# A change to a kernel

A Trainium2 kernel in raw Bass. Each change is traced through the code before it is run; then its result is given, and at the end why.

## The inputs

From the reference program:

~~~python
kernel_name = 'mk_gps_d2_gnn_r16_a771d1'
~~~

The reference program's inputs, by name, type and shape:

~~~text
x: float32 [625, 1024]
src: int32 [20000]
dst: int32 [20000]
edge_type_8: int32 [20000]
L0_gnn_weight: float32 [8, 1024, 1024]
L0_gnn_root: float32 [1024, 1024]
L0_gnn_bias: float32 [1024]
L0_gnn_w_gate: float32 [2048, 1024]
L0_gnn_b_gate: float32 [1024]
L0_mix_Wq: float32 [1024, 1024]
L0_mix_bq: float32 [1024]
L0_mix_Wk: float32 [1024, 1024]
L0_mix_bk: float32 [1024]
L0_mix_Wv: float32 [1024, 1024]
L0_mix_bv: float32 [1024]
L0_mix_Wo: float32 [1024, 1024]
L0_mix_bo: float32 [1024]
L0_ffn_q_nw: float32 [255, 1024]
L0_ffn_q_nb: float32 [255]
L0_ffn_q_w1: float32 [256, 1024, 16]
L0_ffn_q_b1: float32 [256, 16]
L0_ffn_q_w2: float32 [256, 16, 1024]
L0_ffn_q_b2: float32 [256, 1024]
L0_ffn_k_nw: float32 [255, 1024]
L0_ffn_k_nb: float32 [255]
L0_ffn_k_w1: float32 [256, 1024, 16]
L0_ffn_k_b1: float32 [256, 16]
L0_ffn_k_w2: float32 [256, 16, 1024]
L0_ffn_k_b2: float32 [256, 1024]
L0_ffn_v_nw: float32 [255, 1024]
L0_ffn_v_nb: float32 [255]
L0_ffn_v_w1: float32 [256, 1024, 16]
L0_ffn_v_b1: float32 [256, 16]
L0_ffn_v_w2: float32 [256, 16, 1024]
L0_ffn_v_b2: float32 [256, 1024]
L0_ffn_f_nw: float32 [255, 1024]
L0_ffn_f_nb: float32 [255]
L0_ffn_f_w1: float32 [256, 1024, 16]
L0_ffn_f_b1: float32 [256, 16]
L0_ffn_f_w2: float32 [256, 16, 1024]
L0_ffn_f_b2: float32 [256, 1024]
L1_gnn_W: float32 [1024, 1024]
L1_gnn_b: float32 [1024]
L1_mix_Wq: float32 [1024, 1024]
L1_mix_bq: float32 [1024]
L1_mix_Wk: float32 [1024, 1024]
L1_mix_bk: float32 [1024]
L1_mix_Wv: float32 [1024, 1024]
L1_mix_bv: float32 [1024]
L1_mix_Wo: float32 [1024, 1024]
L1_mix_bo: float32 [1024]
L1_ffn_index_b: int32 [128]
L1_ffn_index_t: int32 [128]
L1_ffn_sw1: float32 [512, 1024]
L1_ffn_sb1: float32 [512]
L1_ffn_sw2: float32 [512, 1024]
L1_ffn_sb2: float32 [512]
L1_ffn_sw3: float32 [1024, 512]
L1_ffn_sb3: float32 [1024]
L1_ffn_s_ln_g: float32 [512]
L1_ffn_s_ln_b: float32 [512]
L1_ffn_sg_w: float32 [1, 1024]
L1_ffn_sg_b: float32 [1]
L1_ffn_eg_w: float32 [8, 1024]
L1_ffn_eg_b: float32 [8]
L1_ffn_exp_bias: float32 [8]
L1_ffn_ew1: float32 [8, 512, 1024]
L1_ffn_eb1: float32 [8, 512]
L1_ffn_ew2: float32 [8, 512, 1024]
L1_ffn_eb2: float32 [8, 512]
L1_ffn_ew3: float32 [8, 1024, 512]
L1_ffn_eb3: float32 [8, 1024]
L1_ffn_sel_ln_g: float32 [512]
L1_ffn_sel_ln_b: float32 [512]
~~~

## The kernel

This version passes the check below. Parts that the changes do not touch are left out, as marked.

~~~python
from contextlib import ExitStack
import concourse.bass as bass
from concourse import mybir
F32 = mybir.dt.float32
F32R = mybir.dt.float32r
F16 = mybir.dt.float16
I32 = mybir.dt.int32
U32 = mybir.dt.uint32
ALU = mybir.AluOpType
ACT = mybir.ActivationFunctionType
AX = mybir.AxisListType
N = 625
NT = 5
TP = 628
TH = 314
D = 1024
KD = 8
NE = 20000
EJ = 160
# ... lines 20 to 25 stand in the diff
    for t in ts:
        if t is None:
            continue
        if isinstance(t, list):
            yield from flat(t)
        else:
            yield t
class Lane:
    def __init__(self, sem, soft=False):
        self.sem, self.n, self.steps, self.passed, self.soft = sem, 0, [], {}, soft
    def wait(self, *tickets):
        for sem, v in flat(tickets):
            k = id(sem)
            if self.passed.get(k, 0) < v:
                self.passed[k] = v
                self.steps.append(lambda e, s=sem, v=v: e.wait_ge(s, v))
    def do(self, fn, *tickets):
        self.wait(*tickets)
        self.n += 1
        self.steps.append(lambda e: fn(e).then_inc(self.sem, 1))
        return (self.sem, self.n)
    def quiet(self, fn, *tickets):
        self.wait(*tickets)
        self.steps.append(fn)
    def dma(self, slot, out, in_, *tickets):
        before, sem, ticket = slot.next(self)
        self.wait(before, *tickets)
        self.steps.append(lambda e: e.dma_start(out, in_).then_inc(sem, 16))
        return ticket
    def rows(self, slot, pair, few, *tickets):
        before, sem, ticket = slot.next(self)
# ... lines 57 to 68 left out
        self.steps.append((lambda e: fit(e, (32, 48, 64))) if few else lambda e: start(e, None))
# ... lines 70 to 73 left out
    def scatter(self, slot, dst, idx, src, last, *tickets, few=None):
        return self.rows(slot, lambda r: (dst, bass.IndirectOffsetOnAxis(idx[:r], 0), src[:r], None, last), few,
                         *tickets)
    def run(self, e):
        for s in self.steps:
            s(e)
class Chain:
# ... lines 81 to 89 left out
    def queue(self):
        for lane in self.lanes:
            lane.wait(self.ready)
            lane.steps.append(lambda e, lane=lane: self.run(e, lane))
    def run(self, e, lane):
        v = self.value[id(lane)] = e.value_load(self.flag, min_val=0, max_val=1)
        with e.If(v > 0):
# ... lines 97 to 99 left out
            for times, steps in self.parts:
                ns, nd = len(steps), sum(d for _, _, d in steps)
                if times == 1:
                    self.steps(e, lane, steps, base, 16 * dmas, 0)
                else:
                    with e.Fori(0, times) as i:
                        self.steps(e, lane, steps, i * ns + base, i * (16 * nd) + 16 * dmas, i)
# ... lines 107 to 110 left out
    def steps(self, e, lane, steps, base, dmas, i):
        d = 0
        for k, (l, fn, is_dma) in enumerate(steps):
# ... lines 114 to 122 left out
class Region:
    def __init__(self, nc, ctx, name, words):
        with nc.sbuf_tensor(name, [128, words], F32) as f:
            pass
# ... lines 127 to 129 left out
class Carve:
    def __init__(self, mem, start, end):
        self.mem, self.at, self.end = mem, start, end
    def both(self, words):
        at = slice(self.at, self.at + words)
        self.at += words
        assert self.at <= self.end
        return self.mem.f[:, at], self.mem.r[:, at]
    def __call__(self, words, dt=F32):
        f, r = self.both(words)
        return r if dt is F32R else f if dt is F32 else f.bitcast(dt)
# ... lines 141 to 149 left out
        before = (c.sem, c.n) if c.n else None
# ... lines 151 to 169 left out
def tt(L, out, a, b, op, *w):
    return L.do(lambda e: e.tensor_tensor(out, a, b, op), *w)
def ts(L, out, a, s1, op0, *w, s2=None, op1=None):
    if op1 is None:
        return L.do(lambda e: e.tensor_scalar(out, a, s1, None, op0=op0), *w)
    return L.do(lambda e: e.tensor_scalar(out, a, s1, s2, op0=op0, op1=op1), *w)
def stt(L, out, a, s, b, op0, op1, *w):
    return L.do(lambda e: e.scalar_tensor_tensor(out, a, s, b, op0=op0, op1=op1), *w)
def cpy(L, out, a, *w):
    return L.do(lambda e: e.tensor_copy(out, a), *w)
# ... lines 180 to 183 left out
def red(L, out, a, op, *w):
    return L.do(lambda e: e.tensor_reduce(out, a, axis=AX.X, op=op), *w)
# ... lines 186 to 199 left out
class Kernel:
    def __init__(self, nc, ctx, I, out, upto):
        self.nc, self.ctx, self.I, self.out, self.upto = nc, ctx, I, out, upto
        sem = lambda n: ctx.enter_context(nc.semaphore(n))
        self.V, self.A, self.T, self.P, self.S = [Lane(sem("count_" + n), n == "gpsimd") for n in
                                                  ("vector", "scalar", "tensor", "gpsimd", "sync")]
        self.sem = sem
        self.lanes = [self.V, self.A, self.T, self.P, self.S]
# ... lines 208 to 212 left out
        self.X = sb("X", 10048)
        self.Y = sb("Y", 10240)
        self.G = sb("G", 14336)
        self.C = sb("C", 2200)
        self.ps = ctx.enter_context(nc.psum_tensor("ps", [128, 8, 512], F32))
# ... lines 218 to 229 left out
    def const(self, words, dt=F32):
        c = Carve(self.C, self.cpos, 2200)
# ... lines 232 to 234 left out
    def mark(self, name):
        pass
# ... lines 237 to 240 left out
    def lend(self, raws, *free):
        self.lent += raws
        self.spare += [(x, list(free), self.slot()) for x in raws]
# ... lines 244 to 248 left out
    def load(self):
# ... lines 250 to 263 left out
        self.inload.append((s, raw, slot, self.S.dma(slot, raw, self.chunks[i], free), spare))
        return True
    def split(self):
# ... lines 267 to 277 left out
        v = [tt(self.V, lo[:, :n], raw[:, :n], hi[:, :n], ALU.subtract, a)]
        if self.share:
            v.append(tt(self.P, lo[:, n:], raw[:, n:], hi[:, n:], ALU.subtract, a))
        self.inring.append((hi, lo, v, s))
        if any(raw is x for x in self.lent):
            self.spare.append((raw, v, slot))
        return True
    def prep(self, n):
        while self.load():
            pass
# ... lines 288 to 292 left out
    def consts(self):
        V, P = self.V, self.P
        m = Carve(self.G, 6880, 8192)
        it, row, col, s0 = m(128, I32), m(640, I32), m(1, I32), self.Y[:16, 0:1024].bitcast(I32)
        self.ident = self.const(128)
        self.tri = self.const(64, F16)
        self.ones16 = self.const(64, F16)
        self.iota = self.const(320, F16)
# ... lines 301 to 315 left out
        cpy(P, self.iota, row, q)
        cpy(P, self.iotap, col, r)
# ... lines 318 to 322 left out
        pads = self.pads(self.X, mset(P, self.zero, 0.0))
# ... lines 324 to 326 left out
        ts(P, self.valid, self.tok1, float(N), ALU.is_le, w, pads)
        def rest():
            s1 = P.do(lambda e: e.iota(s0, [[8, 2], [1, 8], [0, 64]], base=0, channel_multiplier=-1), (P.sem, P.n))
            self.ready = ts(P, self.sel[:16, :], s0, 0.0, ALU.is_equal, s1)
        return rest
# ... lines 332 to 339 left out
    def newton(self, r, v, eps, tmp, *w):
        V = self.V
        a = stt(V, tmp, v, eps, r, ALU.add, ALU.mult, *w)
        a = stt(V, tmp, tmp, -0.5, r, ALU.mult, ALU.mult, a)
        return stt(V, r, tmp, 1.5, r, ALU.add, ALU.mult, a)
    def root(self, mv, M, w):
        return act(self.A, mv[:M, 2:3], mv[:M, 1:2], ACT.Sqrt, w, bias=self.eps[:M, :])
    def norm_scale(self, mv, w):
        V = self.V
# ... lines 349 to 351 left out
        return stt(V, q[2], q[0], -1.0, q[3], ALU.mult, ALU.mult, a)
# ... lines 353 to 357 left out
    def split_T(self, src, M, t, hi, lo, *w, banks=(5, 6, 7)):
# ... lines 359 to 361 left out
        for q in range(2):
# ... lines 363 to 369 left out
            c = (slice(None), slice(4 * q, 4 * q + 4), slice(t * 128, t * 128 + M))
            a = acopy(self.A, hi[c], p, pe)
            v = tt(self.V, lo[c], p, hi[c], ALU.subtract, a)
# ... lines 373 to 382 left out
        for _, fn in now:
# ... lines 384 to 442 left out
    def bcast(self, dst, src, slot, *w):
        return self.S.dma(slot, dst, src.partition_broadcast(128), *w)
# ... lines 445 to 448 left out
    def input_tiles(self, XN, S0, st, mvs, rest):
        V, A, P, S, G = self.V, self.A, self.P, self.S, self.G
        xh, xl = self.xk(self.X)
        x = [self.Y[:, 5160 + t * D:5160 + (t + 1) * D] for t in range(4)] + [G[:, 0:D]]
        xn = [G[:, (1 + t) * D:(2 + t) * D] for t in range(NT)]
        ld, nw, self.xw, self.s0w, self.xnw = [], [None] * NT, [None] * NT, [], []
        for t in range(NT):
            ld.append(S.dma(self.slot(), x[t][:ROWS[t], :], self.I["x"][t * 128:t * 128 + ROWS[t], :]))
# ... lines 457 to 472 left out
        def put(t):
            M = ROWS[t]
            r = slice(t * 128, t * 128 + M)
# ... lines 476 to 484 left out
        rest()
# ... lines 486 to 495 left out
    def gnn0(self, xready, S1, S1w, XN, mixdone, post):
        V, A, P, T, S, I = self.V, self.A, self.P, self.T, self.S, self.I
        Y, G = self.Y, self.G
# ... lines 499 to 639 left out
        def evgate(h, t, p, pe):
# ... lines 641 to 646 left out
            L = V if h and t == NT - 1 else P
# ... lines 648 to 669 left out
    def transpose_A(self, Aa, aw, stg):
        V, A, P, T = self.V, self.A, self.P, self.T
# ... lines 672 to 683 left out
        sl = [self.slot() for _ in range(4)]
# ... lines 685 to 705 left out
        V, T = self.V, self.T
# ... lines 707 to 734 left out
    def route(self, dec, dw, R, keep, ml, m, *w, spans=((0, NT),)):
        V, T = self.V, self.T
# ... lines 737 to 741 left out
        rank, top, leaf = m(5), self.const(1), m(5)
# ... lines 743 to 781 left out
        R.update(many=many, manyw=manyw, leaf=leafi.bitcast(U32), liw=liw, leafi=leafi, top=top, topw=topw)
# ... lines 783 to 800 left out
        L = Ls.rearrange("p (g l) -> p g l", g=16)
        Lw = tt(V, L, self.iota[:, 1:257].rearrange("p (g l) -> p g l", g=16),
                lc.unsqueeze(2).to_broadcast([128, 16, 16]), ALU.is_equal, b)
        R.update(idx=idx.bitcast(U32), iw=iw, L=L, Lw=Lw)
        yield
    def leaves(self, trees, rows, rowsw, xg, z, m, mh, mb, gelu, free, bfree, piece, begin=()):
        V, A, P, T, S = self.V, self.A, self.P, self.T, self.S
# ... lines 808 to 827 left out
        def fetch(i):
            R, g = trees[i // 16][1], i % 16
# ... lines 830 to 854 left out
        def first(i):
            j, k, g = i % 2, i // 16, i % 16
            R = trees[k][1]
# ... lines 858 to 892 left out
        def second(i):
            j, g = i % 2, i % 16
            _, R, out, outw = trees[i // 16]
# ... lines 896 to 937 left out
        V = self.V
        top, flag, ready = routes[0]["top"], self.const(1, I32), [R["topw"] for R in routes]
        for R in routes[1:]:
            ready = tt(V, top, top, R["top"], ALU.max, ready)
        return flag, ts(V, flag, top, 128.0, ALU.is_gt, ready)
    def many_tokens(self, trees, flag, ready, rows, gelu, m, m5, m1, *w):
        V, A, P, T = self.V, self.A, self.P, self.T
# ... lines 945 to 953 left out
        I = self.I
        ps = self.ps
# ... lines 956 to 968 left out
        for name, R, out, _ in trees:
# ... lines 970 to 972 left out
        V, A, T, I, ps = self.V, self.A, self.T, self.I, self.ps
# ... lines 974 to 1021 left out
        V, A = self.V, self.A
# ... lines 1023 to 1034 left out
    def prep_rows(self, tree, hi, lo, stg, free, done):
        P, S, T = self.P, self.S, self.T
        name, R, src, srcw = tree
# ... lines 1038 to 1050 left out
    def attention(self, v, kw, qw, XF, xfw, YD, yt, free, unit, X1, x1d, XY, x1y):
        V, A, P, T, S = self.V, self.A, self.P, self.T, self.S
        X, Y, G = self.X, self.Y, self.G
        qh, ql = self.xk(Y)
        kh, kl = self.xk(G)
        name, R, src, srcw = v
# ... lines 1057 to 1066 left out
        for t in range(NT):
            M = ROWS[t]
            d = S.dma(self.slot(), vlf[t][:M, :], src[t * 128:t * 128 + M, :], srcw, free)
            g = P.gather(self.slot(), vhf[t][:M, :], self.I[name + "b2"], R["leaf"][:M, t:t + 1], 255, R["liw"],
# ... lines 1071 to 1075 left out
        def value(t):
            M = ROWS[t]
            b = acopy(A, vh[t][:M, :], vlf[t][:M, :], vd[t])
            vw.append(tt(V, vl[t][:M, :], vlf[t][:M, :], vh[t][:M, :], ALU.subtract, b))
        pw, rw = [None] * NT, [None] * NT
        pfree = [free] * 3
        def scores(t):
# ... lines 1083 to 1085 left out
            c = slice(t * 128, t * 128 + M)
            for k in range(KD):
                for th in range(2):
                    o = self.ps[:M, b0 + th, 0:TH]
                    r = slice(th * TH, th * TH + TH)
                    mm(T, o, qh[:, k, c], kh[:, k, r], k == 0, False)
                    mm(T, o, qh[:, k, c], kl[:, k, r], False, False)
                for th in range(2):
                    r = slice(th * TH, th * TH + TH)
# ... lines 1095 to 1099 left out
            a = red(V, q(0), p0, ALU.max, pe, free)
            b = red(V, q(1), p1, ALU.max)
# ... lines 1102 to 1112 left out
        def flip(t):
            M = ROWS[t]
            c = slice(t * 128, t * 128 + M)
# ... lines 1116 to 1124 left out
            d = tt(V, ql[:, 0:4, c], p, qh[:, 0:4, c], ALU.subtract, a)
            e = tt(V, ql[:113, 4, c], p4, qh[:113, 4, c], ALU.subtract, b)
# ... lines 1127 to 1131 left out
        def values(t):
            M = ROWS[t]
            i = t % 3
            r0 = slice(t * 128, t * 128 + M)
            d = S.dma(self.slot(), yn[i][:M, :], XF[r0, :], xfw, dead[4], yfree[i])
            T.wait(self.bank[4], self.bank[5], vw, ptw[t])
            cs = slice(t * 128, t * 128 + M)
            for c in range(2):
                for j in range(NT):
                    K = ROWS[j]
                    o = self.ps[:M, 4 + c, :]
                    x = slice(c * 512, c * 512 + 512)
# ... lines 1144 to 1147 left out
            a = stt(V, y3, self.ps[:M, 4:6, :], mx[:M, t, 3:4], y3, ALU.mult, ALU.add, pe, d, rw[t])
            self.bank[4] = self.bank[5] = a
            yw[t] = a
            st = self.store(A, self.slot(), YD[r0, :], yn[i][:M, :], a)
            self.ydw.append(st)
        def add(t):
            M = ROWS[t]
            r0 = slice(t * 128, t * 128 + M)
            d = S.dma(self.slot(), xb[:M, :], X1[r0, :], x1d, pfree, self.xyw[-1:])
            b = tt(P, xb[:M, :], xb[:M, :], yn[t % 3][:M, :], ALU.add, yw[t], d)
            self.xyw.append(self.store(P, self.slot(), XY[r0, :], xb[:M, :], b))
# ... lines 1159 to 1189 left out
    def gnn1(self, xready, x2, S2, aw, free, after):
        V, A, P, T, S, I = self.V, self.A, self.P, self.T, self.S, self.I
        G, Y = self.G, self.Y
        xh, xl = self.xk(self.X)
        at = [G.r[:, i * 3140:(i + 1) * 3140].rearrange("p (s c) -> p s c", s=NT) for i in range(2)]
        hh = [Y.r[:, i * 2560:(i + 1) * 2560].rearrange("p (t c) -> p t c", t=NT) for i in range(2)]
# ... lines 1196 to 1204 left out
        def evh(h, t, p, pe):
# ... lines 1206 to 1212 left out
            hw[t] = stt(V, hh[1][:M, t, :], x, dv[:M, t:t + 1], hh[0][:M, t, :], ALU.mult, ALU.subtract, b)
            tfree[i] = hw[t]
            return a
        def aggregate(h):
            nonlocal read
            c = slice(h * 512, (h + 1) * 512)
            for t in range(NT):
# ... lines 1220 to 1223 left out
                for j in range(NT):
                    K = ROWS[j]
                    cs = slice(t * 128, t * 128 + M)
# ... lines 1227 to 1229 left out
                a = stt(V, x2[t][:M, c], o, dv[:M, t:t + 1], x2[t][:M, c], ALU.mult, ALU.add, pe)
# ... lines 1231 to 1239 left out
    def norm512(self, x, M, st, mv, g, b, *w):
        V, A = self.V, self.A
# ... lines 1242 to 1245 left out
        yield
        a = recip(V, q(3), q(2), a)
        a = self.newton(q(3), q(1), 1e-5, q(2), a)
        a = stt(V, q(2), q(0), -1.0, q(3), ALU.mult, ALU.mult, a)
        a = act(A, x, x, ACT.Identity, a, bias=q(2), scale=q(3))
        yield
        a = tt(V, x, x, g, ALU.mult, a)
        yield tt(self.P, x, x, b, ALU.add, a)
    def moe_index(self, m, *w):
        V, P, T, S, I = self.V, self.P, self.T, self.S, self.I
        ii, f = self.const(2, I32), self.const(8)
        eq, lt = m(128), m(128)
        gi, si = self.const(1, I32), self.const(1, I32)
        sl = [self.slot() for _ in range(2)]
        d = [S.dma(sl[0], ii[:, 0:1], I["ib"], *w), S.dma(sl[1], ii[:, 1:2], I["it"], *w)]
        q = lambda i: f[:, i:i + 1]
        a = cpy(V, f[:, 0:2], ii, d, (V.sem, V.n))
# ... lines 1263 to 1266 left out
        c = stt(V, q(1), q(3), float(N), q(1), ALU.mult, ALU.add, c)
        d = ts(V, q(3), q(1), 0.0, ALU.is_ge, c)
        d = tt(V, q(2), q(2), q(3), ALU.mult, d)
        d = ts(V, q(3), q(1), float(N) - 1, ALU.is_le, d)
        d = tt(V, q(2), q(2), q(3), ALU.mult, d)
        e = ts(V, q(4), q(1), 0.0, ALU.max, d, s2=float(N) - 1, op1=ALU.min)
        g = cpy(V, gi, q(4), e)
        g6 = ts(V, q(6), q(2), -100000.0, ALU.mult, g, s2=100000.0, op1=ALU.add)
        g7 = tt(V, q(7), q(6), q(1), ALU.add, g6)
        yield
        T.wait(g7, self.bank[7])
        pe = tr(T, self.ps[:, 7, 0:128], q(7).to_broadcast([128, 128]), self.ident, report=True)
# ... lines 1279 to 1282 left out
        k = red(V, q(5), eq, ALU.max, k)
# ... lines 1284 to 1286 left out
        self.moe = gi.bitcast(U32), g, si.bitcast(U32), k
        yield
    def ffn1(self, x3, xw, X3, x3d, XN3, xn3d, out, free):
        V, A, P, T, S, I = self.V, self.A, self.P, self.T, self.S, self.I
        xh, xl = self.xk(self.X)
        SO = self.dram("SO", [N, D])
        m = Carve(self.Y, 0, 10240)
# ... lines 1294 to 1301 left out
        ti = m(1, I32)
        f = m(8)
        mv, st = [m(4) for _ in range(3)], [m(6) for _ in range(3)]
        m2 = Carve(self.G, 5120, 14336)
# ... lines 1306 to 1313 left out
        lent = [self.Y[:, at + i * 2048:at + (i + 1) * 2048] for i in range(2)] + [self.G[:, m2.at - 2048:m2.at]]
# ... lines 1315 to 1318 left out
        gwd = S.dma(self.slot(), gwf, I["f1gw"], free)
# ... lines 1320 to 1325 left out
        def gates():
# ... lines 1327 to 1336 left out
            c = red(V, q(0), oh, ALU.max, b)
            c = ts(V, oh, oh, q(0), ALU.is_lt, c, s2=100.0, op1=ALU.mult)
            c = tt(V, oh, oh, i8, ALU.add, c)
            c = red(V, q(0), oh, ALU.min, c)
            sel["ti"] = cpy(V, ti, q(0), c)
# ... lines 1342 to 1344 left out
            c = red(V, q(1), es, ALU.add, c)
# ... lines 1346 to 1359 left out
        def ev2(h, t, p, pe):
# ... lines 1361 to 1370 left out
            def flip():
# ... lines 1372 to 1377 left out
                cs = slice(t * 128, t * 128 + M)
                d = acopy(A, sth[:, :, cs], pp, pe, free)
                self.bank[7] = tt(V, stl[:, :, cs], pp, sth[:, :, cs], ALU.subtract, d)
# ... lines 1381 to 1388 left out
        def ev3(h, t, p, pe):
# ... lines 1390 to 1393 left out
            c = slice(h * 512, (h + 1) * 512)
            r = slice(t * 128, t * 128 + M)
# ... lines 1396 to 1398 left out
            sfree[i] = self.store(S, soft[i], SO[r, c], sog[i][:M, :], a)
            sfree[j] = self.store(S, soft[j], out[r, c], sog[j][:M, :], b)
# ... lines 1401 to 1405 left out
        def expert(e, which, acc):
            b = 5 + self.turn % 2
            self.turn += 1
            for g in range(2):
                wh, wl, v, s = self.pop()
                T.wait(v, self.bank[b], sel["xm"])
                for kk in range(4):
                    k = g * 4 + kk
                    n = slice(kk * 512, (kk + 1) * 512)
# ... lines 1415 to 1421 left out
            else:
                mw[which] = stt(V, acc, self.ps[:, b, :], oh[:, e:e + 1], acc, ALU.mult, ALU.add, pe, mw[which])
            self.bank[b] = mw[which]
        def after(g, t):
            if (g, t) == (1, 0):
                f3 = gwf.rearrange("p (k n) -> p k n", k=KD)
                a = acopy(A, gw[:, :, 0, :], f3, gwd)
                sel["gw"] = tt(V, gw[:, :, 1, :], f3, gw[:, :, 0, :], ALU.subtract, a)
# ... lines 1430 to 1443 left out
        sl = [self.slot() for _ in range(5)]
        tiu = ti.bitcast(U32)
        g1 = P.gather(sl[0], osel[:, 0:512], I["eb1"], tiu, 7, sel["ti"], sel["xmread"])
        g2 = P.gather(sl[1], osel[:, 512:1024], I["eb2"], tiu, 7, sel["ti"], sel["xmread"])
# ... lines 1448 to 1451 left out
        self.lend([self.X[:, i * 2048:(i + 1) * 2048] for i in range(4)], xdead)
# ... lines 1453 to 1466 left out
        zw = list(self.norm512(h1, 128, st[2], mv[2], eg, eb, a, bw["eg"], bw["eb"]))
        def flip():
# ... lines 1469 to 1474 left out
            sel["z"] = self.bank[7] = tt(V, zt[1], pp, zt[0], ALU.subtract, d)
# ... lines 1476 to 1481 left out
        tail = Carve(self.Y, 0, 7584)
        e3, sr, xr = tail(D), tail(D), tail(D)
        dead = (T.sem, T.n)
        ge = P.gather(sl[2], e3, I["eb3"], tiu, 7, dead)
        ow = [b, b]
        for e in range(8):
            if e == 2:
                gs_ = P.gather(sl[3], sr, SO, gi, N - 1, sod, dead)
                gx_ = P.gather(sl[4], xr, X3, gi, N - 1, x3d, dead)
            if e == 4:
                a = stt(V, xr, sr, q(3), xr, ALU.mult, ALU.add, gs_, gx_, sel["w"])
                a = stt(V, xr, e3, q(4), xr, ALU.mult, ALU.add, ge, a)
                ohw = ts(V, oh, oh, q(4), ALU.mult, a)
                ow = [stt(V, xr[:, c * 512:(c + 1) * 512], osel[:, c * 512:(c + 1) * 512], q(4),
                          xr[:, c * 512:(c + 1) * 512], ALU.mult, ALU.add, ow[c]) for c in range(2)]
            for c in range(2):
# ... lines 1498 to 1500 left out
                for k in range(4):
                    n = slice(k * 512, (k + 1) * 512)
# ... lines 1503 to 1509 left out
                else:
                    ow[c] = stt(V, acc, self.ps[:, bk, :], oh[:, e:e + 1], acc, ALU.mult, ALU.add, pe, ow[c],
                                ohw if e > 3 else None)
                self.bank[bk] = ow[c]
        self.stores.append(P.scatter(sl[0], out, si, xr, N - 1, ow, siw, outd))
    def load_edges(self, *w):
        S, I = self.S, self.I
        m = Carve(self.G, 6400, 8192)
        e = [m(EJ, I32) for _ in range(3)]
        sl = [self.slot() for _ in range(3)]
        self.edges = e
        self.edgew = [S.dma(sl[i], e[i], I[n], *w) for i, n in enumerate(("src", "dst", "typ"))]
        self.word = self.const(EJ, I32)
        self.addr = self.Y[:, 10048:10048 + EJ].bitcast(I32)
        self.b5 = self.const(EJ, I32)
        self.most = self.const(2)
        self.flagC = self.const(1, I32)
    def rank_edges(self):
        V, P, T, S = self.V, self.P, self.T, self.S
        G = self.G
        src, dst, typ = self.edges
        word, addr, b5 = self.word, self.addr, self.b5
        O = G[:, 0:3200].bitcast(F16)
        L = G[:, 3200:6400].bitcast(F16)
        m = Carve(G, 6880, 8128)
        sh, bi = m(EJ, I32), m(EJ, I32)
        bf, up, wt = [m(EJ // 2, F16) for _ in range(3)]
# ... lines 1537 to 1542 stand in the diff
        sf = self.slot()
        fw = P.dma(sf, self.SORT.rearrange("(p c) o -> p (c o)", p=128), fill, f)
        a = ts(V, word, dst, 7, ALU.logical_shift_left, self.edgew)
        b = ts(V, sh, src, 127, ALU.bitwise_and)
        c = tt(V, word, word, sh, ALU.bitwise_or, a, b)
        a = ts(V, bi, src, 7, ALU.logical_shift_right)
        b = stt(V, bi, bi, 8.0, typ, ALU.mult, ALU.add, a)
        c = cpy(V, bf, bi, b)
        d = ts(V, b5, bi, 5.0, ALU.mult)
        d = ts(V, up, dst, float(DL), ALU.is_ge, self.edgew)
        d = ts(V, wt, up, 15.0, ALU.mult, d, s2=1.0, op1=ALU.add)
        yield
        O3 = O.rearrange("p (j b) -> p j b", b=40)
        for j in range(0, EJ, 32):
            o = tt(V, O3[:, j:j + 32, :], bf[:, j:j + 32].unsqueeze(2).to_broadcast([128, 32, 40]),
                   self.iota[:, 0:40].unsqueeze(1).to_broadcast([128, 32, 40]), ALU.is_equal, c, self.ready,
                   self.rfreeY)
            yield
        O4 = O.rearrange("p (J i b) -> p J i b", i=10, b=40)
        L4 = L.rearrange("p (J i b) -> p J i b", i=10, b=40)
        B3 = B16.rearrange("p (J b) -> p J b", b=40)
        w3 = wt.rearrange("p (J i) -> p J i", i=10)
        a = mset(V, L4[:, :, 0, :], 0.0, fw)
        for i in range(1, 11):
            x = L4[:, :, i, :] if i < 10 else B3
            b = tt(V, x, O4[:, :, i - 1, :], w3[:, :, i - 1:i].to_broadcast([128, 16, 40]), ALU.mult, o, d)
            a = tt(V, x, x, L4[:, :, i - 1, :], ALU.add, a, b)
            if i % 2 == 0:
# ... lines 1571 to 1580 stand in the diff
            return stt(V, lower, upper, -16.0, x, ALU.mult, ALU.add, b)
        a = parts(C3[:, 0], C3[:, 1], B3, a, self.rfreeY)
# ... lines 1583 to 1592 stand in the diff
        z = tt(V, self.most[:, 0:1], self.most[:, 0:1], self.most[:, 1:2], ALU.max, z)
        self.mostw = ts(V, self.flagC, self.most[:, 0:1], float(CAP[0]), ALU.is_gt, z)
        for J in range(15):
# ... lines 1596 to 1641 stand in the diff
        ws, wd = m(NCH), m(NCH)
        so = [m(64, F16) for _ in range(6)]
        w = Carve(self.G, m.at, m.at + NCH)(NCH, I32)
        wi = Carve(self.G, m.at + NCH, m.at + 2 * NCH)(NCH, I32)
        do = [m(TP // 2, F16) for _ in range(6)]
        t = P.dma(self.slot(), w, self.SORT.rearrange("(p c) o -> p (c o)", p=128), self.scattered, *free)
        yield
        a = ts(V, wi, w, 127, ALU.bitwise_and, t, *free)
        b = cpy(V, ws, wi, a)
        a = ts(V, wi, w, 7, ALU.logical_shift_right, b)
        b = cpy(V, wd, wi, a)
        ofree = [b] * 6
        hot = {}
        self.cfree = [list(free), list(free)]
        self.Cw = [[None] * NT for _ in range(8)]
        def hots(k):
            r, s = k // NT, k % NT
            hot[k] = []
            for c in range(5):
                i = (5 * k + c) % 6
                col = (s * 8 + r) * 5 + c
                ts(V, so[i], self.iota[:, 0:128], ws[:, col:col + 1], ALU.is_equal, ofree[i])
                d = slice(0, DL) if c < 3 else slice(DL, TP)
                hot[k].append(ts(V, do[i][:, d], self.iota[:, d], wd[:, col:col + 1], ALU.is_equal))
        hots(0)
        yield
        for k in range(8 * NT):
            r, s = k // NT, k % NT
            T.wait(self.bank[6], self.bank[7])
            for c in range(5):
                i = (5 * k + c) % 6
                T.wait(hot[k][c])
                d, o = (slice(0, DL), self.ps[:, 6, 0:DL]) if c < 3 else (slice(DL, TP), self.ps[:, 7, 0:TP - DL])
# ... lines 1675 to 1680 left out
            yield
    def many_edges(self, *w):
        V, A, P, T = self.V, self.A, self.P, self.T
        m = Carve(self.G, 0, 8192)
        wi, bt = m(EJ, I32), m(EJ, I32)
        ws, wd, bf, me = m(EJ), m(EJ), m(EJ), m(EJ)
        cur = m(1)
        so, do = m(64, F16), m(TP // 2, F16)
        ct = m(TP)
        word, b5 = self.word, self.b5
# ... lines 1691 to 1695 left out
        bits(wi, word, 127, ALU.bitwise_and)
        copy(ws, wi)
        bits(wi, word, 7, ALU.logical_shift_right)
        copy(wd, wi)
        ch.step(V, lambda e, i: e.tensor_scalar(bf, b5, 0.2, 0.25, op0=ALU.mult, op1=ALU.add))
        ch.step(V, lambda e, i: e.tensor_scalar(bf, bf, -0.25, None, op0=ALU.add))
        copy(wi, bf)
        bits(bt, wi, 7, ALU.bitwise_and)
        copy(bf, bt)
        bits(wi, wi, 3, ALU.logical_shift_right)
# ... lines 1706 to 1709 left out
        for j in range(EC):
# ... lines 1711 to 1713 left out
            def mul(e, i, j=j):
                e.matmul(self.ps[:, 5, 0:TH], so, do[:, 0:TH], start=j == 0, stop=j == EC - 1)
                return e.matmul(self.ps[:, 6, 0:TH], so, do[:, TH:TP], start=j == 0, stop=j == EC - 1)
# ... lines 1717 to 1724 left out
    def pads(self, base, *w):
        v = base.r[:, 0:2 * KD * TP].rearrange("p (a b) -> p a b", b=TP)[:, :, N:TP]
        return cpy(self.P, v, self.zero.unsqueeze(2).to_broadcast([128, 2 * KD, TP - N]), *w)
    def mix(self, name, sin, sinw, sout, layer, xready, yfree, mfree, piece, keepx=None, post=None, feed=None):
        nc, V, A, T, S = self.nc, self.V, self.A, self.T, self.S
        I = self.I
        piece = piece or (lambda: None)
        xh, xl = self.xk(self.X)
        Y, G = self.Y, self.G
        m = Carve(G, 8128, 14336)
# ... lines 1735 to 1743 left out
        Kt = Y[:, 0:2560].rearrange("p (t c) -> p t c", t=5)
        Vt = Y[:, 2560:2560 + 2600].rearrange("p (t j c) -> p t j c", t=5, j=4)
        sl = self.slot()
        slq = self.slot()
        tq0 = S.dma(slq, bqc, I[name + "bq"], mfree)
# ... lines 1749 to 1755 left out
        for h in range(2):
            kw, vw = [None] * 5, [None] * 5
            bk = self.bcast(bc[:, 0:512], I[name + "bk"][0:1, h * 512:(h + 1) * 512], sl, bfree)
            def evk(h, t, p, pe):
# ... lines 1760 to 1765 left out
                kw[t] = stt(V, Kt[:M, t, :], a, 0.0, b, ALU.max, ALU.add, z, kread, yfree)
# ... lines 1767 to 1772 left out
            bv = self.bcast(bc[:, 512:1024], I[name + "bv"][0:1, h * 512:(h + 1) * 512], sl, bfree)
# ... lines 1774 to 1787 left out
            for jj in range(4):
# ... lines 1789 to 1796 left out
                for q in range(2):
                    r = slice(q * 64, q * 64 + 64)
                    a = cpy(V, kvb[r, j, r], self.ps[r, bb, r], pe, z1)
                    c = 8 + (j % 4) * 2 + q
                    b = cpy(V, ks[r, j, c:c + 1], self.ps[r, bb, 128:129], z1)
# ... lines 1802 to 1805 left out
        oh, ol = self.xk(self.Y)
        of = self.Y[:, KD * TP:2 * KD * TP].rearrange("p (k t) -> p k t", k=KD)
# ... lines 1808 to 1815 left out
        def attend(j, th):
# ... lines 1817 to 1827 left out
            if jj == 3 and th == 1:
# ... lines 1829 to 1832 left out
                nw[g] = tt(V, rnl, rn, rnh, ALU.subtract, c)
        def scale(j, th):
# ... lines 1835 to 1845 left out
            ow[j][th] = tt(V, ol[:, j, th * TH:(th + 1) * TH], o, oh[:, j, th * TH:(th + 1) * TH], ALU.subtract, b)
        T.wait(self.ready)
        for c4 in range(4):
            hi, lo, v, s = self.pop(0)
            for jj in range(2):
# ... lines 1851 to 1853 left out
                for k in range(KD):
# ... lines 1855 to 1868 left out
                    for th in range(2):
                        sl_ = slice(th * TH, (th + 1) * TH)
# ... lines 1871 to 1873 left out
                    for th in range(2):
                        sl_ = slice(th * TH, (th + 1) * TH)
# ... lines 1876 to 1878 left out
                a = ts(V, tq, p, bqc[:, j:j + 1], ALU.add, pe, tq0, tqfree, s2=0.0, op1=ALU.min)
# ... lines 1880 to 1900 left out
        bo = self.bcast(bc2, I[name + "bo"], sl)
        n = 0
        def evo(h, t, p, pe):
# ... lines 1904 to 1907 left out
            d = S.dma(sls[i], sbuf[i][:M, :], sin[t * 128:t * 128 + M, h * 512:(h + 1) * 512], sfree[i], sinw)
# ... lines 1909 to 1925 left out
def program(nc, ins, out, upto=99):
    ctx = ExitStack()
    with ctx:
        K = Kernel(nc, ctx, ins, out, upto)
        I = ins
# ... lines 1931 to 1958 left out
        K.chunks += [I["ew3"][g] for g in range(16)]
        V, A, T, P, S = K.V, K.A, K.T, K.P, K.S
        rest = K.consts()
        XN = K.dram("XN", [N, D])
        S0 = K.dram("S0", [N, D])
        S1 = K.dram("S1", [N, D])
        xh, xl = K.xk(K.X)
        sts = K.const(24)
        mv8 = K.const(40)
        flip, put = K.input_tiles(XN, S0, sts, mv8[:, 0:20], rest)
        K.load_edges()
        rk = []
        def feed(k, t):
            if k == 3 and t < 3:
                flip(t + 2)
            if k == 0 and t == 0:
                flip(1)
            if k == 3 and t < 3:
                put(t)
            if k == 0 and t == 4:
                put(3)
                put(4)
                K.rfreeY = [K.xnw, K.s0w, (T.sem, T.n)]
                rk.append(K.rank_edges())
            if t == 4:
# ... lines 1984 to 1991 stand in the diff
        x1d, xfd, xfw = [], [], [None] * NT
        mvf = mv8.rearrange("p (f t) -> p f t", f=8)
        stf = [K.G[:, 10064 + 12 * t:10076 + 12 * t] for t in range(NT)]
        got = {}
        def scale(*tiles):
            a = K.ffn_scale(mvf[:, :, tiles[0]:tiles[-1] + 1], [got[t][2] for t in tiles])
            def apply():
                for t in tiles:
                    x1, xf, _ = got[t]
                    M = ROWS[t]
                    b = act(A, xf[:M, :], x1[:M, :], ACT.Identity, a, bias=mvf[:M, 2, t:t + 1],
                            scale=mvf[:M, 3, t:t + 1])
                    xfd.append(K.store(P, K.slot(), XF[t * 128:t * 128 + M, :], xf[:M, :], b))
                    K.defer(4 if t < 2 else 4 + (t > 2), lambda t=t, xf=xf, b=b: flip(t, xf, b))
            def flip(t, xf, b):
                xfw[t] = K.split_T(xf, ROWS[t], t, xh, xl, b, K.xdead)
            if tiles[0]:
                K.defer(3, apply)
            else:
                apply()
        def post(t, h, x1, xf, w):
            M = ROWS[t]
            if h == 0:
                if t == 0:
                    mset(V, mvf[:, 0:2, :], 1.0)
                K.half_stats(x1, M, stf[t], 0, w, K.ATw)
                return
            x1d.append(K.store(S, K.slot(), X1[t * 128:t * 128 + M, :], x1[:M, :], w))
# ... lines 2020 to 2030 left out
        mt, mk = Carve(K.G, 0, 10048), Carve(K.G, 10048, 14336)
        R = {n: {} for n in "qkvf"}
        nb = Carve(K.G, 13312, 14336)
# ... lines 2034 to 2038 left out
        route = {"q": K.route(*dec["q"][:2], R["q"], mk, mt, mt)}
# ... lines 2040 to 2043 left out
        raws = [K.Y[:, i * 2048:(i + 1) * 2048] for i in range(4)]
        lent += raws
        K.lend(raws, free)
        begin = [K.Y[:, 8192 + i * D:9216 + i * D] for i in range(2)]
# ... lines 2048 to 2053 left out
        trees = [("f" + n, R[n], Q[n], []) for n in "qkv"]
        qw, kw, yt = [], [], [None] * NT
        kh, kl = K.xk(K.G)
        stg = [K.X[:, 9024:10048], K.G[:, 13312:14336]]
        prep = {}
        def pieces(i):
            if i in (0, 6):
                n = "kv"[i // 6]
                m = Carve(K.G, at, 5952)
                route[n] = K.route(*dec[n][:2], R[n], mk, m, m, now())
            if i < 12:
                next(route["kv"[i // 6]], None)
            if i == 12:
                K.recall(lent)
                prep["many"] = K.too_many([R[n] for n in "qkv"])
            if i == 16:
                assert K.returned(lent)
                K.many_tokens(trees, *prep["many"], XF, False, Carve(K.Y, 0, 10048), Carve(K.G, 0, 5120), Carve(K.G, 5120, 10048),
                              [(L.sem, L.n) for L in K.lanes if L.n], trees[0][3], xfd)
                prep["q"] = K.prep_rows(trees[0], *K.xk(K.Y), stg, now(), qw)
# ... lines 2074 to 2080 left out
        m = Carve(K.G, 10512, 13312)
        mx = Carve(K.X, 0, 9024)
        xg = [mx(D) for _ in range(2)]
        z += [acopy(A, x, K.zero.to_broadcast([128, D]), free) for x in xg]
        K.leaves(trees, XF, xfd, xg, z, mx, m, m, False, free, bfree, pieces, begin)
        free = now()
        ff = K.decide("ff", kh, kl, yt, K.X[:, 9216:9472], Carve(K.G, 12976, 14336), free)
        def unit():
            next(ff[2])
            if len(ff[1]) == 2:
                route["f"] = K.route(*ff[:2], R["f"], Carve(K.G, 11072, 11216), Carve(K.G, 11216, 11932),
                                     Carve(K.Y, 4164, 5024), now(), spans=((0, 2), (2, 4), (4, NT)))
            if len(ff[1]) in (2, 4):
                next(route["f"])
        x2 = [K.Y[:, 5120 + t * D:5120 + (t + 1) * D] for t in range(NT)]
        x1w = [None] * NT
        def x1y(t):
            x1w[t] = S.dma(K.slot(), x2[t][:ROWS[t], :], XY[t * 128:t * 128 + ROWS[t], :], K.xyw[t], now(), K.ydw)
        K.attention(trees[2], kw, qw, XF, xfd, YD, yt, free, unit, X1, x1d, XY, x1y)
        tree = ("ff", R["f"], Q["f"], [])
        xn2 = [K.Y[:, t * D:(t + 1) * D] for t in range(NT)]
        free = now() + K.ydw + K.xyw
        atw, x2b = [], [None] * NT
        mx = Carve(K.X, 0, 9024)
        xg = [mx(D) for _ in range(2)] + [K.X[:, 9024:10048]]
        z = [acopy(A, x, K.zero.to_broadcast([128, D]), free) for x in xg]
        for _ in route["f"]:
            pass
        many = K.too_many([R["f"]])
        ax, y4 = [None] * NT, []
        flent = [K.G[:, i * 2048:(i + 1) * 2048] for i in range(4)]
        def early(i):
# ... lines 2113 to 2117 left out
            if i == 1:
                for x, src in ((x2[4], X1), (xn2[4], YD)):
                    y4.append(S.dma(K.slot(), x[:ROWS[4], :], src[512:N, :], free))
# ... lines 2121 to 2123 left out
            if step == 0 and 0 <= t < NT:
                M = ROWS[t]
                ax[t] = P.gather(K.slot(), xn2[t][:M, :], I["ffb2"], R["f"]["leaf"][:M, t:t + 1], 255, R["f"]["liw"],
# ... lines 2127 to 2131 left out
        K.leaves([tree], YD, K.ydw, xg, z, mx, Carve(K.G, 10048, 11072), Carve(K.G, 11216, 12976), True, free, free, early)
        assert K.returned(flent)
        K.prep(2)
        K.many_tokens([tree], *many, YD, True, Carve(K.X, 0, 10048), Carve(K.Y, 0, 5120), Carve(K.G, 6280, 10048),
# ... lines 2136 to 2139 left out
        fd = [S.dma(sx[t], xn2[t][:ROWS[t], :], Q["f"][t * 128:t * 128 + ROWS[t], :], tree[3], x2b[t])
              for t in range(NT)]
        zx = K.pads(K.X, free)
# ... lines 2143 to 2169 left out
        def post(t, w):
            M = ROWS[t]
            i = t % 2
            if t == 0:
                K.zx = K.pads(K.X, K.xkdone)
# ... lines 2175 to 2183 left out
        mi = K.moe_index(Carve(K.G, 7304, 8128), mfree)
        x3w = K.mix("m1", SX, gd, None, 1, x2t, gd, mfree, lambda: next(mi, None), keepx=x3, post=post)
        free = now()
        K.ffn1(x3, x3t, X3, x3d, XN3, xn3d, out, free)
        S.wait(K.stores)
        with nc.Block() as block:
            block.sync(S.run)
# ... lines 2191 to 2194 left out
def layout(i):
# ... lines 2196 to 2202 left out
    def edges(e, pad):
        return np.concatenate([e, np.full(128 * EJ - NE, pad, e.dtype)]).reshape(EJ, 128).T
# ... lines 2205 to 2258 left out
~~~

## The check

Each version is built for the chip and then run in the instruction-level simulator with its race detector on. The run must end, and the outputs must be finite and agree with the reference within bounds. A version can fail by a data race, a semaphore race, a deadlock, NaN or inf, wrong values, a read of memory that it has not written, or a refusal by the build. The simulator fills memory that was never written with NaN and refuses most reads of bytes that still belong to an earlier tile. The race detector takes semaphore waits and drains, with what follows from them, as order. Queue order serves between TensorE's matmuls and transposes, except in the row-tile case below; on another engine it does not order a compute instruction's write after an earlier compute instruction's read, whatever the distance. It also counts as data races, when nothing orders them, two engines on one PSUM bank and 32-partition quadrant, reads included; two matmuls from different row tiles of one tiling mode into one bank and quadrant; and two Pool instructions in which different Q7 cores both read or both write the same 16 partitions, the cores being counted from each operand's start partition. A wait on an engine's compute instruction covers its earlier compute instructions. Most reads of SBUF or PSUM bytes last written under another tensor's name are refused, padding included.

## Change 1, to the kernel above

~~~diff
--- before.py
+++ after.py
@@ -20,6 +20,7 @@
 EC = 157
 DL = 240
 CAP = 384, 256
+SP = 0, 3, 3, 0
 NCH = 200
 ROWS = [128, 128, 128, 128, 113]
 def flat(ts):
@@ -1537,6 +1538,7 @@
         B16 = m(320, F16)
         T16 = m(40, F16)
         T32 = m(80)
+        r0 = m(EJ)
         self.SORT = self.dram("SORT", [128 * NCH, 1], I32)
         fill = self.G[:, 3200:3400].bitcast(I32)
         f = mset(P, fill, 1023 * 128, self.ready, self.rfreeY)
@@ -1571,10 +1573,12 @@
                 yield
         m = Carve(self.Y, 5160, 10048)
         C3 = m(640, F16).rearrange("p (h J b) -> p h J b", h=2, b=40)
+        fold = [m(n, F16) for n in (800, 400, 200, 100)]
+        m = Carve(G, 3200, 6400)
         P2 = m(640, F16).rearrange("p (h J b) -> p h J b", h=2, b=40)
-        R, half = m(800, F16), [m(400, F16), m(200, F16), m(100, F16)]
-        rank = [m(EJ) for _ in range(4)]
-        ri, r7 = m(EJ, I32), m(EJ, I32)
+        fold = [fold, [m(n, F16) for n in (800, 400, 200, 100)]]
+        rank, rest = [r0, m(EJ), m(EJ)], m(40)
+        ri, r7 = sh, bi
         def parts(lower, upper, x, *w):
             b = ts(V, upper, x, 0.0625, ALU.mult, *w, s2=1536 - 0.46875, op1=ALU.add)
             b = ts(V, upper, upper, -1536.0, ALU.add, b)
@@ -1583,10 +1587,24 @@
         a = red(V, T32.rearrange("p (h b) -> p h b", h=2), C3.rearrange("p h J b -> p h b J"), ALU.add, a)
         a = cpy(V, T16, T32, a)
         yield
+        def extract(q, k, *w):
+            J = slice(4 * q, 4 * q + 4)
+            Rs = [y.rearrange("p (c b) -> p c b", c=40) for y in fold[k > 0]]
+            R4 = fold[k > 0][0].rearrange("p (J i b) -> p J i b", i=10, b=40)
+            x = L4[:, J, :, :] if k == 0 else P2[:, k - 1, J, :].unsqueeze(2).to_broadcast([128, 4, 10, 40])
+            e = tt(V, R4, x, O4[:, J, :, :], ALU.mult, *w)
+            for i in range(3):
+                n = 20 >> i
+                e = tt(V, Rs[i + 1], Rs[i][:, :, 0:n], Rs[i][:, :, n:2 * n], ALU.add, e)
+            return red(V, rank[k][:, 40 * q:40 * q + 40], Rs[3], ALU.add, e)
+        e = None
+        for q in range(4):
+            e = extract(q, 0, e, a)
+            yield
         T.wait(a, self.bank[7])
         mm(T, self.ps[:, 7, 0:80], self.tri, T16, True, True)
         pe = mm(T, self.ps[:, 7, 80:160], self.ones16, T16, True, True, report=True)
-        a = ts(V, P2[:, :, 0, :], self.ps[:, 7, 0:80].rearrange("p (h b) -> p h b", h=2), 1000.0, ALU.min, pe)
+        a = ts(V, P2[:, :, 0, :], self.ps[:, 7, 0:80].rearrange("p (h b) -> p h b", h=2), 1000.0, ALU.min, pe, e)
         z = red(V, self.most, self.ps[:, 7, 80:160].rearrange("p (h b) -> p h b", h=2), ALU.max)
         self.bank[7] = [a, z]
         z = ts(V, self.most[:, 1:2], self.most[:, 1:2], float(CAP[0] - CAP[1]), ALU.add, z)
@@ -1596,46 +1614,40 @@
             a = tt(V, P2[:, :, J + 1, :], P2[:, :, J, :], C3[:, :, J, :], ALU.add, a)
             if J % 5 == 4:
                 yield
-        R4 = R.rearrange("p (J i b) -> p J i b", i=10, b=40)
-        Rs = [x.rearrange("p (c b) -> p c b", c=40) for x in (R, *half)]
-        e = None
-        for q in range(4):
-            J = slice(4 * q, 4 * q + 4)
-            for k in range(3):
-                x = L4[:, J, :, :] if k == 0 else P2[:, k - 1, J, :].unsqueeze(2).to_broadcast([128, 4, 10, 40])
-                e = tt(V, R4, x, O4[:, J, :, :], ALU.mult, a, e)
-                for i in range(3):
-                    n = 20 >> i
-                    e = tt(V, Rs[i + 1], Rs[i][:, :, 0:n], Rs[i][:, :, n:2 * n], ALU.add, e)
-                e = red(V, rank[k][:, 40 * q:40 * q + 40], Rs[3], ALU.add, e)
-                yield
-        r, lower, upper, x = rank
-        b = ts(V, x, r, 0.0625, ALU.mult, e, s2=-0.46875, op1=ALU.add)
-        b = cpy(V, ri, x, b)
-        b = cpy(V, x, ri, b)
-        c = stt(V, r, x, -16.0, r, ALU.mult, ALU.add, b)
-        c = tt(V, lower, lower, r, ALU.add, c)
-        b = tt(V, upper, upper, x, ALU.add, b)
-        b = tt(V, upper, upper, lower, ALU.subtract, b, c)
-        b = tt(V, upper, upper, up, ALU.mult, b)
-        b = tt(V, r, lower, upper, ALU.add, b)
-        yield
-        a = cpy(V, ri, r, b)
-        b = ts(V, r7, ri, 127, ALU.bitwise_and, a)
-        c = ts(V, ri, ri, 7, ALU.logical_shift_right, b)
-        b = stt(V, addr, r7, float(NCH), b5, ALU.mult, ALU.add, b)
-        c = tt(V, addr, addr, ri, ALU.add, c, b)
-        c = stt(V, addr, up, float(CAP[0] // 128), addr, ALU.mult, ALU.add, c)
-        d = stt(V, r, up, float(CAP[0] - CAP[1]), r, ALU.mult, ALU.add, a)
-        d = ts(V, r7, r, float(CAP[0]), ALU.is_ge, d, b, s2=100000.0, op1=ALU.mult)
-        d = tt(V, addr, addr, r7, ALU.add, c, d)
         sl = [self.slot() for _ in range(6)]
         self.share = 0
         P.wait(fw)
-        for j in range(EC):
-            P.scatter(sl[j % 6], self.SORT, addr[:, j:j + 1].bitcast(U32), word[:, j:j + 1], 128 * NCH - 1, d)
+        for q in range(4):
+            for k in (1, 2):
+                e = extract(q, k, a, e)
+                yield
+            J = slice(40 * q, 40 * q + 40)
+            r, lower, upper, x = [y[:, J] for y in rank] + [rest]
+            rq, r7q, upq, aq = ri[:, J], r7[:, J], up[:, J], addr[:, J]
+            b = ts(V, x, r, 0.0625, ALU.mult, e, s2=-0.46875, op1=ALU.add)
+            b = cpy(V, rq, x, b)
+            b = cpy(V, x, rq, b)
+            c = stt(V, r, x, -16.0, r, ALU.mult, ALU.add, b)
+            c = tt(V, lower, lower, r, ALU.add, c)
+            b = tt(V, upper, upper, x, ALU.add, b)
+            b = tt(V, upper, upper, lower, ALU.subtract, b, c)
+            b = tt(V, upper, upper, upq, ALU.mult, b)
+            b = tt(V, r, lower, upper, ALU.add, b)
+            f = cpy(V, rq, r, b)
+            b = ts(V, r7q, rq, 127, ALU.bitwise_and, f)
+            c = ts(V, rq, rq, 7, ALU.logical_shift_right, b)
+            b = stt(V, aq, r7q, float(NCH), b5[:, J], ALU.mult, ALU.add, b)
+            c = tt(V, aq, aq, rq, ALU.add, c, b)
+            c = stt(V, aq, upq, float(CAP[0] // 128), aq, ALU.mult, ALU.add, c)
+            d = stt(V, r, upq, float(CAP[0] - CAP[1]), r, ALU.mult, ALU.add, f)
+            d = ts(V, r7q, r, float(CAP[0]), ALU.is_ge, d, b, s2=100000.0, op1=ALU.mult)
+            d = tt(V, aq, aq, r7q, ALU.add, c, d)
+            for j in range(40 * q, min(40 * q + 40, EC)):
+                P.scatter(sl[j % 6], self.SORT, addr[:, j:j + 1].bitcast(U32), word[:, j:j + 1], 128 * NCH - 1, d)
+            for _ in range(SP[q]):
+                yield
         self.scattered = [x.ticket() for x in sl]
-        self.ranked = [d, o, a]
+        self.ranked = [d, o, f]
         yield
     def build_C(self, cb, m, *free):
         V, A, P, T = self.V, self.A, self.P, self.T
@@ -1984,8 +1996,7 @@
                 next(rk[0])
         xw = K.xw
         sw = K.mix("m0", S0, K.s0w, S1, 0, xw, [K.ready], [K.ready], lambda: next(rk[0], None), feed=feed)
-        for _ in rk[0]:
-            pass
+        print('left', len(list(rk[0])))
         mixdone = [sw, (T.sem, T.n), (V.sem, V.n), (A.sem, A.n)]
         X1, XF, YD, XY = [K.dram(n, [N, D]) for n in ("X1", "XF", "YD", "XY")]
         Q = {n: K.dram("F" + n, [N, D]) for n in "qkvf"}
~~~

### Trace

1. Hunks in order.
   - `SP = 0, 3, 3, 0`: new module tuple, a count of extra yields.
   - `r0 = m(EJ)`: 160 more words in the `Carve(G, 6880, 8128)`.
   - Layout: `C3` and a first `fold` set (800, 400, 200, 100 words) in Y from 5160. `P2`, a second `fold` set, two rank arrays and `rest` (40 words) in G from 3200. `ri, r7 = sh, bi`.
   - `extract(q, k)` is made a function. The four k = 0 calls move before the bank-7 matmuls, and `P2[:, :, 0, :]` also waits `e`.
   - The k = 1, 2 extractions, address arithmetic and scatters now run per quarter. `self.share = 0` and `P.wait(fw)` move earlier.
   - `self.ranked = [d, o, f]`. The tail loop becomes `print('left', len(list(rk[0])))`.

2. Space. G carve: `sh`, `bi` reach 7200; three 80-word arrays reach 7440; `B16` 7760; `T16` 7800; `T32` 7880; `r0` 8040, below 8128. Y carve: 5160 + 640 + 1500 = 7300, below 10048. G second carve: 3200 + 640 = 3840, + 1500 = 5340, + 320 = 5660, + 40 = 5700, below 6400. No `Carve` assertion fires. `addr` at Y 10048..10208 lies outside all of these.

3. Does the second G carve destroy live data? `L = G[:, 3200:6400].bitcast(F16)` occupies the same words, and `L4` is read by `extract(q, 0)`. All four of those calls are emitted before `a = ts(V, P2[:, :, 0, :], ..., pe, e)`. The `e` there is the ticket of the last k = 0 reduction, and a wait on it covers every earlier Vector read of `L4`. The k = 0 scratch is `fold[0]` in Y and its result is `r0` at 7880, so neither touches L. The first writes of `fold[1]` and `rank[1]` come through `extract(0, 1, a, e)`, after `P2`. After that point k is never 0, so `L4` is dead.

4. The fill buffer is also at G 3200..3400. Its DMA read ends at `fw`; `mset(V, L4[:, :, 0, :], 0.0, fw)` put that wait on Vector long before `P2`. Closed.

5. Do `sh` and `bi` still hold something when reused? `sh` is last read by the bitwise_or into `word`; `bi` by `cpy(V, bf, bi, b)` and the `b5` multiply. The first reuse, `cpy(V, rq, x, b)`, waits a `b` that itself waited `e`, far later on Vector. `many_edges` reads `word` and `b5`, not `bi`. No conflict. For `r0`, the `consts` scratch in that G range is written by gpsimd before `self.ready`, and the one-hot loop has already waited `self.ready`.

6. `extract` by hand, q = 0, k = 0. `R4` has 4·10·40 = 1600 F16 elements in 800 words, and `x` is `L4[:, 0:4]` of the same shape. Folds: n = 20 writes 40×20 (400 words), n = 10 writes 40×10 (200), n = 5 writes 40×5 (100). `red` gives 40 columns into `rank[0][:, 0:40]`. q = 3 fills 120..159. Each next call waits the previous `e`, so overwriting `R4` after its readers is ordered. For k = 1, 2 the broadcast `P2[:, k - 1, J, :]` waits `a`, the last prefix add. Operands are the same F16 shapes as the removed lines.

7. Quarter arithmetic, q = 0. `x` is all of `rest`; `r`, `lower`, `upper` are 40-column slices. The chain `b`, `c`, `b`, `c` matches the removed lines. `f` takes the place of the old `a`, so `a` remains the `P2` ticket for the next quarter's `extract(q, k, a, e)`. The earlier `f` (the fill memset) was already consumed. `r` is rewritten under a wait on `f`; `r7q` is rewritten under a wait on `b`, its reader. At q = 1, is `rest` rewritten while still read? `ts(V, x, r, ..., e)` waits a ticket later than every q = 0 Vector instruction, so it is not. At q = 3 the same holds.

8. Scatters. q = 0 issues j = 0..39, q = 1 40..79, q = 2 80..119, q = 3 120..156 by `min(40 * q + 40, EC)`: 157 in all, as before. Each waits `d`, the final write of `aq`. While those DMAs read `addr` columns 0..39, Vector writes `aq` columns 40..79, which are disjoint bytes. `word` is not written again. `P.wait(fw)` precedes the first scatter, so the fill of SORT is complete. Every scatter goes through `slot.next`, which returns a `before` ticket, and `x.ticket()` is taken after the last one. How slots are handed out is left out.

9. Can the earlier gpsimd waits deadlock? Each wait names a ticket already issued when the wait is appended, so emission order is a valid topological order. `self.share = 0` earlier merely sends more splits wholly to Vector; `split` takes the gpsimd part only `if self.share:`. The computation of `n` is left out, but zero was already its value later in the same kernel.

10. Yields. Before: 1 + 5 + 5 + 1 + 3 + 12 + 1 + 1 = 29. After: 1 + 5 + 5 + 1 + 4 + 3 + 8 + 6 + 1 = 34. The feed's bare `next(rk[0])` can only be further from exhaustion. Does the longer tail collide with `mix` writing Y through `oh, ol = self.xk(self.Y)`? The last use of `C3` and `fold[0]` is now before yield 19, whereas Y scratch formerly lived to the end, near 28. The Y use ends earlier. What runs longer is in G below 8128, while `m = Carve(G, 8128, 14336)` is the scratch of `mix`. Any remainder is emitted by `list(rk[0])` before `mixdone` takes the Vector ticket, and before anything printed uses `scattered` or `ranked`.

11. Bank 7. The two matmuls move from after 12 yields to after 16. They are guarded by `T.wait(a, self.bank[7])`, and `self.bank[7] = [a, z]` hands the bank on to whoever takes it next. Could a piece now be drawn while `mix` holds an unevacuated group in bank 7? Those lines are left out; the printed protocol shows nothing broken.

12. `self.ranked = [d, o, f]`: `d` of q = 3 is later than all reads of O and `P2`, so a wait on it covers those reads at least as before. The `print` only consumes the generator.

13. Weighing. The riskiest new access is `P2` and `fold[1]` over `L`, closed by the added `e` wait on `P2[:, :, 0, :]` and by finishing every k = 0 extraction first. The remaining doubt is the shifted bank-7 use and slot reuse inside unprinted parts of `mix`. No printed line leads to a fault, so a pass is the expected result.

Verdict before the run: it passes the check (chance of passing: 77 in 100).

### Result

The version passed the check.

## Why change 1 passed

A near version failed with a data race:

~~~text
RaceCondition: Single-core race (core 0)
WRITE(X) without proper synchronization with prior op READ(X_r) which is PE instruction #369, but this WRITE is only synchronized with PE instructions through #300.
Prior Instruction I-16197 :  PE Matmult out=[dt.float32@ps_set:[[4096, 128], [1, 512]]] in=[dt.float32r@ring_r_set+5120:[[16384, 128], [1, 512]], dt.float32r@X_r_set+8792:[[10048, 128], [1, 128]]] start_tensor_calc=False stop_tensor_calc=False tile_size=(128, 128) tile_position=(0, 0) 
[cut]
~~~

From that version to this one (the hunks that bear on the fault; 2 others are left out):

~~~diff
--- before.py
+++ after.py
@@ -1539,4 +1539,5 @@
         T16 = m(40, F16)
         T32 = m(80)
+        r0 = m(EJ)
         self.SORT = self.dram("SORT", [128 * NCH, 1], I32)
         fill = self.G[:, 3200:3400].bitcast(I32)
@@ -1571,11 +1572,11 @@
             if i % 2 == 0:
                 yield
-        m = Carve(self.Y, 8320, 10048)
+        m = Carve(self.Y, 5160, 10048)
         C3 = m(640, F16).rearrange("p (h J b) -> p h J b", h=2, b=40)
+        fold = [m(n, F16) for n in (800, 400, 200, 100)]
+        m = Carve(G, 3200, 6400)
         P2 = m(640, F16).rearrange("p (h J b) -> p h J b", h=2, b=40)
-        rank, rest = [m(EJ), m(EJ)], m(40)
-        m = Carve(self.X, 8320, 10048)
-        R, half = m(800, F16), [m(400, F16), m(200, F16), m(100, F16)]
-        rank.append(m(EJ))
+        fold = [fold, [m(n, F16) for n in (800, 400, 200, 100)]]
+        rank, rest = [r0, m(EJ), m(EJ)], m(40)
         ri, r7 = sh, bi
         def parts(lower, upper, x, *w):
@@ -1587,8 +1588,8 @@
         a = cpy(V, T16, T32, a)
         yield
-        R4 = R.rearrange("p (J i b) -> p J i b", i=10, b=40)
-        Rs = [x.rearrange("p (c b) -> p c b", c=40) for x in (R, *half)]
         def extract(q, k, *w):
             J = slice(4 * q, 4 * q + 4)
+            Rs = [y.rearrange("p (c b) -> p c b", c=40) for y in fold[k > 0]]
+            R4 = fold[k > 0][0].rearrange("p (J i b) -> p J i b", i=10, b=40)
             x = L4[:, J, :, :] if k == 0 else P2[:, k - 1, J, :].unsqueeze(2).to_broadcast([128, 4, 10, 40])
             e = tt(V, R4, x, O4[:, J, :, :], ALU.mult, *w)
@@ -1598,5 +1599,5 @@
             return red(V, rank[k][:, 40 * q:40 * q + 40], Rs[3], ALU.add, e)
         e = None
-        for q in range(2):
+        for q in range(4):
             e = extract(q, 0, e, a)
             yield
@@ -1604,5 +1605,5 @@
         mm(T, self.ps[:, 7, 0:80], self.tri, T16, True, True)
         pe = mm(T, self.ps[:, 7, 80:160], self.ones16, T16, True, True, report=True)
-        a = ts(V, P2[:, :, 0, :], self.ps[:, 7, 0:80].rearrange("p (h b) -> p h b", h=2), 1000.0, ALU.min, pe)
+        a = ts(V, P2[:, :, 0, :], self.ps[:, 7, 0:80].rearrange("p (h b) -> p h b", h=2), 1000.0, ALU.min, pe, e)
         z = red(V, self.most, self.ps[:, 7, 80:160].rearrange("p (h b) -> p h b", h=2), ALU.max)
         self.bank[7] = [a, z]
@@ -1618,5 +1619,5 @@
         P.wait(fw)
         for q in range(4):
-            for k in range(q < 2, 3):
+            for k in (1, 2):
                 e = extract(q, k, a, e)
                 yield
~~~

The rank steps run inside `K.mix("m0", ...)`, whose projections still read X. The decisive point is that the passing layout puts no scratch there: `m = Carve(self.Y, 5160, 10048)` holds C3 and the k = 0 folds, and `m = Carve(G, 3200, 6400)` holds P2, the second folds and two ranks, with `r0` elsewhere in G.

The near version used `m = Carve(self.X, 8320, 10048)`, with R at words 8320 to 9120. Its message names a PE read at `X_r_set+8792` of 128 columns, in a tensor of row step 10048. 8792 = 5024 + 6 × 628, the low half's k = 6 row, and words 8792 to 8920 lie inside R. The writer is cut; likely it is the multiply into R4. Its tickets, `e` and `a`, come from Vector, and the message says the write is ordered with PE only through #300, not #369. The rule, from the check and the message: a write needs a semaphore path from the earlier read on the other engine.

The new G placement lies over L. Every k = 0 extraction, the last reader of L4, precedes `P2[:, :, 0, :]`, and the added `e` orders that write after them. Y from 5160 starts where Vt, `2560:2560 + 2600`, ends.

On a chip. No chip run of this version is shown, and a pass in the simulator leaves that open.

The trace in hindsight. The forecast was right. Steps 3 and 10 decided it: L4 is dead before P2 is written, and C3 and `fold[0]` are finished before yield 19 (recounted: 12 + 4 + 3).

Step 5 is false in "the `consts` scratch in that G range": the carves printed in `consts`, 128 + 640 + 1 words from 6880, end at 7649, while `r0` is 7880 to 8040. Step 10 is false in "What runs longer is in G below 8128": `addr`, at Y 10048 to 10208, is also written to the end, harmlessly past that 10048 boundary.

Steps 8 and 11 rested partly on left-out lines, slot handout and the bank-7 users in `mix`; the pass settles both for the simulator.

To carry over. When scratch for work interleaved with another phase is moved, compare its word range with every operand that phase still reads on other engines, and find the ticket that orders the first new write after the last such read. Where it covers words of an older buffer, all readers of those words must be issued first and ordered before a compute instruction's new write by a wait or an explicit drain.
